# Expert weight loading in the sync queue: first-layer and second-layer weights issued as separate loads in a new order

A Trainium2 kernel in raw Bass, reviewed for correctness before it was run.

## The reference

~~~python
import numpy as np
import jax
import jax.numpy as jnp
def _softmax(x, axis=-1):
    return jax.nn.softmax(x, axis=axis)
def _gelu(x):
    return jax.nn.gelu(x, approximate=True)
def _silu(x):
    return jax.nn.silu(x)
def _sigmoid(x):
    return jax.nn.sigmoid(x)
def _layernorm(x, axis=-1, eps=1e-05):
    m = jnp.mean(x, axis=axis, keepdims=True)
    v = jnp.var(x, axis=axis, keepdims=True)
    return (x - m) / jnp.sqrt(v + eps)
def _scatter_add(tgt, idx, src, axis=0):
    return tgt.at[idx].add(src)
def _segment_sum(src, seg, n):
    return jax.ops.segment_sum(src, seg, n)
kernel_name = 'mk_gps_d1_gnn_r8_3ffd64'
def setup_inputs(seed: int=0):
    np.random.seed(seed)
    _w = jnp.asarray
    def _rec_inputs():
        import jax
        import jax.numpy as jnp
        _gk = jax.random.key(seed)
        x = -0.0002117 + 1 * jax.random.normal(jax.random.fold_in(_gk, 1), (6250, 256), jnp.float32)
        _s = jax.random.randint(jax.random.fold_in(_gk, 2), (50000,), 0, 6250, jnp.int32)
        _d = jax.random.randint(jax.random.fold_in(_gk, 3), (50000,), 0, 6250, jnp.int32)
        _loop = jnp.arange(6250, dtype=jnp.int32)
        src = jnp.concatenate([_s, _d, _loop])
        dst = jnp.concatenate([_d, _s, _loop])
        _o = jnp.argsort(dst, stable=True)
        src = src[_o]
        dst = dst[_o]
        edge_weight = jax.random.uniform(jax.random.fold_in(_gk, 12), (106250,), jnp.float32, 0.0, 1)
        return (x, src, dst, edge_weight)
    x, src, dst, edge_weight = _rec_inputs()
    def _L0_gnn_setup():
        import jax, jax.numpy as jnp
        import numpy as np
        N_NODES = 12500
        N_EDGES = 200000
        D_IN = 256
        D_OUT = 256
        key = jax.random.key(seed)
        k1, k2, k3, k4, k5 = jax.random.split(key, 5)
        x = jax.random.normal(k1, (N_NODES, D_IN), dtype=jnp.float32)
        edge_src = jax.random.randint(k2, (N_EDGES,), 0, N_NODES, dtype=jnp.int32)
        edge_dst = jax.random.randint(k3, (N_EDGES,), 0, N_NODES, dtype=jnp.int32)
        edge_val = jax.random.uniform(k4, (N_EDGES,), dtype=jnp.float32)
        stdv = 1.0 / np.sqrt(D_OUT)
        weight = jax.random.uniform(k5, (D_IN, D_OUT), dtype=jnp.float32, minval=-stdv, maxval=stdv)
        return {'x': x, 'edge_src': edge_src, 'edge_dst': edge_dst, 'edge_val': edge_val, 'weight': weight}
    _L0_gnn_all = _L0_gnn_setup()
    _L0_gnn_in = {k: v for k, v in _L0_gnn_all.items() if k in ('weight',)}
    del _L0_gnn_all
    def _L0_mix_setup():
        import jax, jax.numpy as jnp
        import numpy as np
        HEADS = 8
        DIM_HEAD = 64
        EPS = 1e-05
        def _inst_norm_lastdim(t):
            mu = jnp.mean(t, axis=-1, keepdims=True)
            var = jnp.mean(jnp.square(t - mu), axis=-1, keepdims=True)
            return (t - mu) * jax.lax.rsqrt(var + EPS)
        key = jax.random.key(seed)
        k1, k2, k3, k4 = jax.random.split(key, 4)
        b, n, dim = (4, 1024, 256)
        inner = HEADS * DIM_HEAD
        x = jax.random.normal(k1, (b, n, dim), dtype=jnp.float32)
        Wqkv = jax.random.normal(k2, (3 * inner, dim), dtype=jnp.float32) * (1.0 / np.sqrt(dim))
        Wout = jax.random.normal(k3, (dim, inner), dtype=jnp.float32) * (1.0 / np.sqrt(inner))
        bout = jax.random.normal(k4, (dim,), dtype=jnp.float32) * 0.01
        return {'x': x, 'Wqkv': Wqkv, 'Wout': Wout, 'bout': bout}
    _L0_mix_all = _L0_mix_setup()
    _L0_mix_in = {k: v for k, v in _L0_mix_all.items() if k in ('Wqkv', 'Wout', 'bout')}
    del _L0_mix_all
    def _L0_ffn_setup():
        import jax, jax.numpy as jnp
        import numpy as np
        B, S, H, F, E, K = (8, 512, 256, 512, 16, 2)
        EPS = 1e-05
        key = jax.random.key(seed)
        ks = jax.random.split(key, 9)
        sc = 0.02
        return {'x': jax.random.normal(ks[0], (B, S, H), dtype=jnp.float32), 'gate_w': jax.random.normal(ks[1], (H, E), dtype=jnp.float32) * sc, 'gate_b': jnp.zeros((E,), dtype=jnp.float32), 'w1': jax.random.normal(ks[2], (E, H, F), dtype=jnp.float32) * sc, 'b1': jnp.zeros((E, F), dtype=jnp.float32), 'w2': jax.random.normal(ks[3], (E, F, H), dtype=jnp.float32) * sc, 'b2': jnp.zeros((E, H), dtype=jnp.float32), 'gamma': jnp.ones((H,), dtype=jnp.float32), 'beta': jnp.zeros((H,), dtype=jnp.float32)}
    _L0_ffn_all = _L0_ffn_setup()
    _L0_ffn_in = {k: v for k, v in _L0_ffn_all.items() if k in ('gate_w', 'gate_b', 'w1', 'b1', 'w2', 'b2', 'gamma', 'beta')}
    del _L0_ffn_all
    return {'x': x, 'src': src, 'dst': dst, 'edge_weight': edge_weight, 'L0_gnn_weight': _L0_gnn_in['weight'], 'L0_mix_Wqkv': _L0_mix_in['Wqkv'], 'L0_mix_Wout': _L0_mix_in['Wout'], 'L0_mix_bout': _L0_mix_in['bout'], 'L0_ffn_gate_w': _L0_ffn_in['gate_w'], 'L0_ffn_gate_b': _L0_ffn_in['gate_b'], 'L0_ffn_w1': _L0_ffn_in['w1'], 'L0_ffn_b1': _L0_ffn_in['b1'], 'L0_ffn_w2': _L0_ffn_in['w2'], 'L0_ffn_b2': _L0_ffn_in['b2'], 'L0_ffn_gamma': _L0_ffn_in['gamma'], 'L0_ffn_beta': _L0_ffn_in['beta']}
def reference(x, src, dst, edge_weight, L0_gnn_weight, L0_mix_Wqkv, L0_mix_Wout, L0_mix_bout, L0_ffn_gate_w, L0_ffn_gate_b, L0_ffn_w1, L0_ffn_b1, L0_ffn_w2, L0_ffn_b2, L0_ffn_gamma, L0_ffn_beta):
    import jax
    import jax.numpy as jnp
    def _L0_gnn_ref(x, edge_src, edge_dst, edge_val, weight):
        import jax, jax.numpy as jnp
        import numpy as np
        N_NODES = 12500
        N_EDGES = 200000
        D_IN = 256
        D_OUT = 256
        msgs = x[edge_src] * edge_val[:, None]
        agg = jax.ops.segment_sum(msgs, edge_dst, num_segments=x.shape[0])
        return agg @ weight
    def _L0_mix_ref(x, Wqkv, Wout, bout):
        import jax, jax.numpy as jnp
        import numpy as np
        HEADS = 8
        DIM_HEAD = 64
        EPS = 1e-05
        def _inst_norm_lastdim(t):
            mu = jnp.mean(t, axis=-1, keepdims=True)
            var = jnp.mean(jnp.square(t - mu), axis=-1, keepdims=True)
            return (t - mu) * jax.lax.rsqrt(var + EPS)
        b, n, dim = x.shape
        qkv = jnp.einsum('bnc,fc->bnf', x, Wqkv)
        q, k, v = jnp.split(qkv, 3, axis=-1)
        def to_heads(t):
            return t.reshape(b, n, HEADS, DIM_HEAD).transpose(0, 2, 1, 3)
        q, k, v = (to_heads(q), to_heads(k), to_heads(v))
        k = _inst_norm_lastdim(k)
        v = _inst_norm_lastdim(v)
        dots = jnp.einsum('bhnd,bhne->bhde', k, v)
        out = jnp.einsum('bhnd,bhde->bhne', q, dots) / n
        out = out.transpose(0, 2, 1, 3).reshape(b, n, HEADS * DIM_HEAD)
        return jnp.einsum('bnf,cf->bnc', out, Wout) + bout
    def _L0_ffn_ref(x, gate_w, gate_b, w1, b1, w2, b2, gamma, beta):
        import jax, jax.numpy as jnp
        import numpy as np
        B, S, H, F, E, K = (8, 512, 256, 512, 16, 2)
        EPS = 1e-05
        gate_logits = x @ gate_w + gate_b
        topk_vals, topk_idx = jax.lax.top_k(gate_logits, K)
        topk_w = jax.nn.softmax(topk_vals, axis=-1)
        h = jax.nn.relu(jnp.einsum('bsh,ehf->bsef', x, w1) + b1)
        expert_out = jnp.einsum('bsef,efh->bseh', h, w2) + b2
        sel = jnp.take_along_axis(expert_out, topk_idx[:, :, :, None], axis=2)
        moe = jnp.sum(topk_w[..., None] * sel, axis=2)
        y = x + moe
        mu = jnp.mean(y, axis=-1, keepdims=True)
        var = jnp.var(y, axis=-1, keepdims=True)
        return (y - mu) / jnp.sqrt(var + EPS) * gamma + beta
    xn = _layernorm(x, axis=-1)
    x = x + _L0_gnn_ref(xn, src, dst, edge_weight, L0_gnn_weight) + _L0_mix_ref(xn[None], L0_mix_Wqkv, L0_mix_Wout, L0_mix_bout)[0]
    x = x + _L0_ffn_ref(_layernorm(x, axis=-1)[None], L0_ffn_gate_w, L0_ffn_gate_b, L0_ffn_w1, L0_ffn_b1, L0_ffn_w2, L0_ffn_b2, L0_ffn_gamma, L0_ffn_beta)[0]
    return x
_drawn_inputs = setup_inputs
def setup_inputs(seed=0):
    import zlib
    import numpy as np
    out = dict(_drawn_inputs(seed))
    spreads = {'L0_ffn_gate_b': (0.0, 0.317),
     'L0_ffn_b1': (0.0, 0.8),
     'L0_ffn_b2': (0.0, 0.302),
     'L0_ffn_gamma': (1.0, 0.2),
     'L0_ffn_beta': (0.0, 0.1)}
    factors = {'L0_mix_bout': 8.0}
    for name, (base, spread) in spreads.items():
        noise = np.random.default_rng([zlib.crc32(name.encode()), seed]).standard_normal(out[name].shape)
        drawn = base * np.exp(spread * noise) if base else spread * noise
        out[name] = jnp.asarray(drawn.astype(out[name].dtype))
    for name, factor in factors.items():
        out[name] = (out[name] * factor).astype(out[name].dtype)
    return out
~~~

## The kernel before

This version passed the check below.

Parts that the change does not touch are left out, as marked.

~~~python
from contextlib import ExitStack
import concourse.bass as bass
from concourse import mybir
F32 = mybir.dt.float32
I32 = mybir.dt.int32
U32 = mybir.dt.uint32
ALU = mybir.AluOpType
ACT = mybir.ActivationFunctionType
AX = mybir.AxisListType
P = 128
N = 6250
D = 256
KD = D // P
CH = 7
NC = 7
NT = NC * CH
NP = NT * P
PADDED = NP - N
HEADS, DH = 8, 64
INNER = HEADS * DH
NJ = INNER // P
EPS = 1e-5
EDGES = 106250
GT = 4
BG = 2 * CH
BT = BG * GT
NB = -(-EDGES // (BT * P))
NG = NB * BG
ET = NB * BT
HG = CH
HB = BT // 2
RING = 14
W = 128
GW = 448
NW = NP // GW
E, F = 16, 512
FC = F // P
TS = 256
CA = 3
NA = CA * CH * P
B0 = NC
ROUNDS = NC - CA - 1
STARTS = [(B0, CA)] + [(B0 + 3 + 2 * i, CA + 1 + i) for i in range(ROUNDS)]
def expert_tiles(rows, multiple):
    return -(-((rows + E * (TS - 1)) // TS) // multiple) * multiple
SA = expert_tiles(2 * NA, 6)
PER = 6
LATE = SA - PER * ROUNDS
SB = expert_tiles(2 * (N - NA), 2)
NS = SA + SB
XROWS = [SA * TS, SB * TS + TS]
ZR = [-(-n // (NC * P)) for n in XROWS]
assert HB % RING == 0 and NB == B0 + 2 + 2 * ROUNDS
W1ROW = KD * F + FC
W2ROW = FC * D
W2BROW = W2ROW + D
LEAD = BG
def gps_layer(nc, x, src, dst, first_dst, edge_w, gnn_w, wkv, wq, wout, bout, gate_w, gate_b,
              w1b, w2b, gamma, beta, out):
    table = nc.dram_tensor("normed_rows", (NP, D), F32, kind="Internal").ap()
    xs = [nc.dram_tensor(f"rows_by_slot{i}", (NC * ZR[i] * P, D), F32, kind="Internal").ap() for i in range(2)]
    ys = [nc.dram_tensor(f"results_by_slot{i}", (XROWS[i], D), F32, kind="Internal").ap() for i in range(2)]
    with ExitStack() as ctx:
        def sb(name, shape, dt=F32):
            return ctx.enter_context(nc.sbuf_tensor(name, shape, dt))
        def sem(name):
            return ctx.enter_context(nc.semaphore(name))
# ... lines 68 to 72 left out
        S = sb("S", [P, RING, W])
        gnn_sb = sb("gnn_sb", [P, KD, D])
        M = sb("M", [P, KD, D])
        R = E * max(CA, NC - CA) * CH
# ... lines 77 to 137 left out
        cy = sb("cy", [P, D])
        etab = sb("etab", [1, NS], I32)
        taken = sb("taken", [1, NS], I32)
        small = sb("small", [P, 160])
# ... lines 142 to 158 left out
        ps = ctx.enter_context(nc.psum_tensor("ps", [P, 8, 512], F32))
# ... lines 160 to 229 left out
        scattered = sems("scattered", CH)
        w1_in = sems("w1_in", 2)
        w2_in = sems("w2_in", 2)
        xg_in = sems("xg_in", 2)
        xg_turned = sem("xg_turned")
# ... lines 235 to 255 left out
        f_std = sem("f_std")
        f_rstd = sem("f_rstd")
        f_normed = sem("f_normed")
        f_done = sem("f_done")
        f_out = sems("f_out", CH)
        pool_past = sem("pool_past")
        dve_past = sem("dve_past")
        LEADERS = {"tensor": [group_done, gen_done, tile_turned, kv_done, dots_done, layers_done, gate_done,
                              y_turned, xg_turned, l1_done, l2_done],
                   "vector": [group_added, k_scaled, kv_var_done, x2_done, y_copied, logit_done, y_done,
                              gen_added, half_summed, summed],
                   "scalar": [v_copied, kv_squared, turned_copied, xg_copied, relu_done]}
        ahead = {s for group in LEADERS.values() for s in group}
        def wait(eng, s, n):
            eng.wait_ge(s, n + LEAD if s in ahead else n)
        def start_counters(eng, names):
            for s in names:
                eng.sem_inc(s, LEAD)
        def where_taken(eng, j, work, done, n, by=1):
            work()
        def before(j, s, each):
            return lambda _: None if isinstance(j, int) and j < 2 else each * (j - s)
        def prior(j):
            return 1 if j == 0 else 2
        def chunks(eng, first, last, body):
            with eng.Fori(first, last) as c:
                body(c)
        CONSTS = [(wkv_sb, wkv), (wq_sb, wq), (wout_sb, wout),
                  (gnn_sb[:, :, :], gnn_w), (ew[:, :], edge_w),
                  (gate_sb[:, :, :], gate_w), (src_sb[:, :], src), (dstrel[:, :].bitcast(I32), dst),
                  (base_i[:, :], first_dst.to_broadcast([P, NG])),
                  (bout_b[:, :], bout.to_broadcast([P, D])), (gamma_b[:, :], gamma.to_broadcast([P, D])),
                  (beta_b[:, :], beta.to_broadcast([P, D])), (gb_b[:, :], gate_b.to_broadcast([P, E]))]
        N_CONSTS = 16 * len(CONSTS)
        SHARE = [(BG * k // PER, BG * (k + 1) // PER) for k in range(PER)]
        J0 = SA - LATE
        block = ctx.enter_context(nc.Block())
        @block.sync
        def _(sp):
            def load_x(c):
                for j in range(CH):
                    if not isinstance(c, int):
                        sp.wait_ge(x_in[j], 16 * c)
                    q = c * CH + j
                    sp.dma_start(X2[:, bass.ds(q, 1), :].rearrange("p a d -> p (a d)"),
                                 x[bass.ds(q * P, P), :]).then_inc(x_in[j], 16)
            load_x(0)
            for o, i in CONSTS:
                sp.dma_start(o, i).then_inc(consts_in, 16)
            chunks(sp, 1, NC, load_x)
            def store_table(c):
                sp.wait_ge(normed, CH * c + CH)
                sp.dma_start(table[bass.ds(c * (CH * P), CH * P), :].rearrange("(j p) d -> p j d", p=P),
                             X2[:, bass.ds(c * CH, CH), :]).then_inc(table_out, 16)
            chunks(sp, 0, NC, store_table)
            sp.wait_ge(table_out, 16 * NC)
            sp.wait_ge(flag_ready, 1)
            bad = sp.value_load(flag[0:1, 0:1], min_val=0, max_val=P)
            with sp.If(bad > 0):
                with sp.Fori(0, NG) as g:
                    wait(sp, gen_done, g * NW)
                    sp.dma_start(idx_gen[:, :], src[:, bass.ds(g * GT, GT)]).then_inc(gen_idx_in, 16)
            def load_tile(c, j, again):
                q = c * CH + j
                wait(sp, tile_turned, q - CH + 1 + (NT if again else 0))
                sp.dma_start(tile_in[:, j, :], table[bass.ds(q * P, P), :]).then_inc(tile_loaded[j], 16)
                if again:
                    wait(sp, x2_done, q - CH + 1)
                    sp.dma_start(X2[:, bass.ds(q, 1), :].rearrange("p a d -> p (a d)"),
                                 x[bass.ds(q * P, P), :]).then_inc(x_again[j], 16)
            chunks(sp, 0, NC, lambda c: [load_tile(c, j, False) for j in range(CH)])
            chunks(sp, 0, CA, lambda c: [load_tile(c, j, True) for j in range(CH)])
            def load_rows(part, j, s):
                wait(sp, xg_turned, j - 1)
                sp.dma_start(xg[s], xs[part][bass.ds((j - SA * part) * TS, TS), :].rearrange("(h p) d -> p h d", p=P)).then_inc(xg_in[s], 16)
            def load_weights(j, s):
                def load():
                    e = sp.value_load(etab[0:1, bass.ds(j, 1)], min_val=0, max_val=E - 1)
                    wait(sp, relu_done, j - 1)
                    sp.dma_start(w1_sb[s], w1b[bass.ds(e, 1)].rearrange("a p w -> (a p) w")).then_inc(w1_in[s], 16)
                    wait(sp, y_done, j - 1)
                    sp.dma_start(w2_sb[s], w2b[bass.ds(e, 1)].rearrange("a p w -> (a p) w")).then_inc(w2_in[s], 16)
                where_taken(sp, j, load, (w1_in[s], w2_in[s]), before(j, s, 8), 16)
            def load_tiles(part, i, last=False, store=False):
                for s in range(2):
                    j = 2 * i + s
                    if not (last and s):
                        load_rows(part, j + 1, 1 - s)
                    load_weights(j, s)
                if store:
                    store_a(i - SA // 2 - 1)
            def store_a(q):
                sp.wait_ge(a_done, q + 1)
                sp.dma_start(out[bass.ds(q * P, P), :], cy[:]).then_inc(a_out, 16)
            sp.wait_ge(slots_done, 1)
            for j in range(CH):
                sp.wait_ge(scattered[j], 32 * CA)
            def load_round(i):
                for k in range(PER // 2):
                    load_tiles(0, i * (PER // 2) + k)
                for j in range(CH):
                    load_tile(CA + i, j, True)
            load_rows(0, 0, 0)
            chunks(sp, 0, ROUNDS, load_round)
            for j in range(CH):
                load_tile(NC - 1, j, True)
            chunks(sp, J0 // 2, SA // 2 - 1, lambda i: load_tiles(0, i))
            load_tiles(0, SA // 2 - 1, last=True)
            sp.wait_ge(slots_done, 2)
            for j in range(CH):
                sp.wait_ge(scattered[j], 32 * NC)
            load_rows(1, SA, 0)
            load_tiles(1, SA // 2)
            chunks(sp, SA // 2 + 1, SA // 2 + 1 + CA * CH, lambda i: load_tiles(1, i, store=True))
            for i in range(SA // 2 + 1 + CA * CH, NS // 2):
                load_tiles(1, i, last=(i == NS // 2 - 1))
            sp.wait_ge(a_out, 16 * CA * CH)
            def store_out(c):
                for j in range(CH):
                    q = c * CH + j
                    sp.wait_ge(f_done, q + 1 - CA * CH)
                    sp.dma_start(out[bass.ds(q * P, P), :], tile_in[:, j, :]).then_inc(f_out[j], 16)
            chunks(sp, CA, NC, store_out)
            for j in range(CH):
                sp.wait_ge(f_out[j], 16 * (NC - CA))
        @block.gpsimd
        def _(pool):
            pool.memset(ones[:], 1.0).then_inc(pool_consts, 1)
            pool.memset(eps_t[:], EPS).then_inc(pool_consts, 1)
            pool.memset(aggT[:, :, :], 0.0).then_inc(pool_consts, 1)
            pool.memset(bd, 0.0).then_inc(pool_consts, 1)
            pool.memset(zeros[:], 0.0).then_inc(pool_consts, 1)
            pool.iota(iota[:], [[1, GW]], base=0, channel_multiplier=0, allow_small_or_imprecise_dtypes=True).then_inc(pool_consts, 1)
            pool.wait_ge(pool_consts, 1)
            pool.affine_select(out=ident[:], in_=ones[:], compare_op=ALU.is_equal, fill=0.0, base=0,
                               pattern=[[-1, P]], channel_multiplier=1).then_inc(pool_consts, 1)
            pool.affine_select(out=upper[:], in_=ones[:], compare_op=ALU.is_gt, fill=0.0, base=0,
                               pattern=[[1, P]], channel_multiplier=-1).then_inc(pool_consts, 1)
            pool.iota(small[:, 128:129], [[0, 1]], base=0, channel_multiplier=1,
                      allow_small_or_imprecise_dtypes=True).then_inc(pool_consts, 1)
            pool.wait_ge(table_out, 16 * NC)
            pool.wait_ge(flag_ready, 1)
            bad = pool.value_load(flag[0:1, 0:1], min_val=0, max_val=P)
            with pool.If(bad > 0):
                with pool.Fori(0, NG) as g:
                    pool.wait_ge(gen_idx_in, 16 * (g + 1))
                    pool.sem_inc(pool_past)
                    for t in range(GT):
                        pool.indirect_dma_start(
                            out=ring[:, t, :], out_offset=None, in_=table,
                            in_offset=bass.IndirectOffsetOnAxis(ap=idx_gen[:, t:t + 1], axis=0),
                        ).then_inc(gen_gathered[t], 16)
                wait(pool, gen_done, NG * NW)
            def stage_idx(b, half):
                pool.tensor_copy(idx[:, half, :], src_sb[:, bass.ds(b * BT + half * HB, HB)]).then_inc(idx_staged, 1)
            pool.wait_ge(consts_in, N_CONSTS)
            stage_idx(0, 0)
            def gather_block(b, last=False):
                for m in range(BT):
                    half = m // HB
                    carries = False
                    if m % HB == 0:
                        pool.wait_ge(idx_staged, 2 * b + half + 1)
                        carries = True
                    if (m - RING) // GT != (m - 1 - RING) // GT:
                        wait(pool, group_done, b * BG + (m - RING) // GT + 1)
                        carries = True
                    if carries:
                        pool.sem_inc(pool_past)
                    if m % HB == RING and not (last and half):
                        stage_idx(b + half, 1 - half)
                    pool.indirect_dma_start(
                        out=ring[:, m % RING, :], out_offset=None, in_=table,
                        in_offset=bass.IndirectOffsetOnAxis(ap=idx[:, half, m % HB:m % HB + 1], axis=0),
                    ).then_inc(gathered[m % RING], 16)
            def scatter(part, c):
                if isinstance(c, int):
                    pool.wait_ge(slots_done, 1 if c == 0 else 2)
                if not (isinstance(c, int) and c == 0):
                    for j in range(CH):
                        pool.wait_ge(scattered[j], 32 * c)
                pool.sem_inc(pool_past)
                pool.tensor_copy(sidx[:, :, :], slot_i[:, :, bass.ds(c * CH, CH)]).then_inc(sidx_staged, 1)
                for j in range(CH):
                    if j == 0:
                        pool.wait_ge(sidx_staged, c + 1)
                    pool.wait_ge(row_ready, c * CH + j + 1)
                    pool.sem_inc(pool_past)
                    for k in range(2):
                        pool.indirect_dma_start(
                            out=xs[part], out_offset=bass.IndirectOffsetOnAxis(ap=sidx[:, k, j:j + 1], axis=0),
                            in_=ring[:, j, :], in_offset=None).then_inc(scattered[j], 16)
            chunks(pool, 0, B0 + 2, gather_block)
            pool.wait_ge(zero_out, 16 * (2 * NC + 1))
            scatter(0, 0)
            chunks(pool, 1, CA, lambda c: scatter(0, c))
            for j in range(CH):
                pool.wait_ge(scattered[j], 32 * CA)
            chunks(pool, B0 + 2, NB - 1, gather_block)
            gather_block(NB - 1, last=True)
            scatter(1, CA)
            chunks(pool, CA + 1, NC, lambda c: scatter(1, c))
            for s in range(2):
                pool.wait_ge(ys_out[s], 16 * (SA // 2))
# ... lines 460 to 499 left out
        def _(act):
# ... lines 501 to 523 left out
            act.dma_start(ys[1][SB * TS:, :].rearrange("(p a) d -> p a d", p=P),
                          zeros[:].unsqueeze(1).to_broadcast([P, TS // P, D])).then_inc(zero_out, 16)
            def kv_tile(b, j, first):
                q = b * CH + j
                if j == 2:
                    zero_slots(b)
                wait(act, kv_done, q - prior(j) + 1)
                copy_turned(q, j)
                if not (first and j == 0):
                    kv_root(q - 1, (j - 1) % CH)
                wait(act, kv_done, q + 1)
# ... lines 535 to 538 left out
            for j in range(CH):
                kv_tile(0, j, True)
            chunks(act, 1, NC, lambda b: [kv_tile(b, j, False) for j in range(CH)])
            kv_root(NT - 1, CH - 1)
            act.wait_ge(t1_done, 1)
# ... lines 544 to 546 left out
            def layers(c1, c2):
# ... lines 548 to 555 left out
                for j in range(CH):
                    if c1 is not None:
# ... lines 558 to 561 left out
                        copy_turned(NT + q, j)
                    if c2 is not None and j + 1 < CH:
                        normed_row(j + 1)
                if c1 is not None:
# ... lines 566 to 568 left out
            def row(out_ap, q):
                return act.activation(out_ap, X2[:, bass.ds(q, 1), :], ACT.Identity,
                                      bias=nmr[:, bass.ds(q, 1)], scale=rstd[:, bass.ds(q, 1)])
            def exp_part(part, c0, c1):
                act.wait_ge(exp_in, part + 1)
                p1 = prob[:, 1, c0 * CH:c1 * CH]
                act.activation(p1, p1, ACT.Exp).then_inc(exp_done, 1)
# ... lines 576 to 584 left out
            def xg_copy(j, s):
                wait(act, xg_turned, j + 1)
                act.copy(xgT[s], xgps.rearrange("p (k t) -> p k t", k=KD)).then_inc(xg_copied, 1)
            def store_y(j, s, part=1):
                wait(act, y_done, j + 1)
                act.dma_start(ys[part][bass.ds((j - SA * part) * TS, TS), :].rearrange("(h p) d -> p h d", p=P), yo[s]).then_inc(ys_out[s], 16)
            def moe_tile(j, s, first=False, last=False, part=1):
                def relu():
                    wait(act, l1_done, j + 1)
# ... lines 594 to 597 left out
                    r.then_inc(relu_done, 1)
                if not last:
                    xg_copy(j + 1, 1 - s)
                where_taken(act, j, relu, (relu_done,), lambda _: j)
                if not first:
                    store_y(j - 1, 1 - s, part)
            layers(0, None)
            chunks(act, 1, CA, lambda c: layers(c, c - 1))
            layers(None, CA - 1)
            exp_part(0, 0, CA)
            rows_chunk(0)
            chunks(act, 1, CA, rows_chunk)
            def one_round(i, c2):
                xg_copy(PER * i, 0)
                for k in range(PER):
                    moe_tile(PER * i + k, k % 2, first=(k == 0), last=(k == PER - 1), part=0)
                store_y(PER * i + PER - 1, 1, part=0)
                layers(CA + i, c2)
            act.wait_ge(slots_done, 1)
            one_round(0, None)
            chunks(act, 1, ROUNDS, lambda i: one_round(i, CA + i - 1))
            layers(NC - 1, NC - 2)
            layers(None, NC - 1)
            xg_copy(J0, 0)
            exp_part(1, CA, NC)
            rows_chunk(CA)
            for j in range(J0, SA):
                moe_tile(j, j % 2, first=(j == J0), last=(j == SA - 1), part=0)
                n = 7 * (j - J0 - 5) // 2
                for i in range(max(n, 0), max(n + 4 - (j - J0) % 2, 0)):
                    if i < CH * (NC - CA - 1):
                        row_for_scatter(CA + 1 + i // CH, i % CH)
            store_y(SA - 1, 1, part=0)
            act.wait_ge(slots_done, 2)
            xg_copy(SA, 0)
            def again_a(q):
                row(ay[:], q).then_inc(a_again, 1)
            def finish_a(q):
# ... lines 636 to 640 left out
                act.activation(cy[:], ay[:], ACT.Identity, bias=small[:, 50:51], scale=small[:, 49:50]).then_inc(a_normed, 1)
            def moe_a(i, first=False):
                q = i - SA // 2
                moe_tile(2 * i, 0, first=first)
                again_a(q)
                moe_tile(2 * i + 1, 1)
                finish_a(q)
            moe_a(SA // 2, first=True)
            chunks(act, SA // 2 + 1, SA // 2 + CA * CH, moe_a)
            for j in range(SA + 2 * CA * CH, NS):
                moe_tile(j, j % 2, last=(j == NS - 1))
            store_y(NS - 1, 1)
            def out_chunk(c):
# ... lines 654 to 668 left out
        def _(dve):
# ... lines 670 to 726 left out
            dve.wait_ge(flag_ready, 1)
            bad = dve.value_load(flag[0:1, 0:1], min_val=0, max_val=P)
            with dve.If(bad > 0):
                dve.wait_ge(table_out, 16 * NC)
# ... lines 731 to 756 left out
            def add_group(h, g, n):
                G = h * HG + g
                start = dve.value_load(base_i[0:1, bass.ds(G, 1)], min_val=0, max_val=NP - W)
                wait(dve, group_done, G + 1)
                wait(dve, group_added, G)
# ... lines 762 to 768 left out
            def kv_recip(q, j):
# ... lines 770 to 775 left out
                dve.tensor_tensor(ks[:, j % 2, :].rearrange("p (h d) -> p h d", d=DH),
                                  wide[j % 2][:, 0:INNER].rearrange("p (h d) -> p h d", d=DH),
                                  kv_s[:, j % 2, :].unsqueeze(2).to_broadcast([P, HEADS, DH]),
                                  ALU.mult).then_inc(k_scaled, 1)
            def kv_step(b, j, first):
                q = b * CH + j
                head = first and j == 0
                if not head:
                    add_group(2 * b, 2 * j - 1, BG)
# ... lines 785 to 792 left out
            for j in range(CH):
                kv_step(0, j, True)
            chunks(dve, 1, NC, lambda b: [kv_step(b, j, False) for j in range(CH)])
            kv_stats(NT - 1, CH - 1)
            kv_recip(NT - 1, CH - 1)
# ... lines 798 to 801 left out
            add_group(2 * B0, -1, BG)
            def layers(c1, c2, h=None, n=HG, selected_first=False):
                def group(g):
                    if g + 1 < n:
                        select(h, g + 1)
                    add_group(h, g, n)
                def logit(j):
                    wait(dve, gate_done, c2 * CH + j + 1)
                    dve.tensor_tensor(logits[:, j, :], wide[j % 2][:, 512:512 + E], gb_b[:], ALU.add).then_inc(logit_done, 1)
                if h is not None and not selected_first:
                    select(h, 0)
                for j in range(CH + 2):
                    if c1 is not None and j < CH:
                        dve.wait_ge(x_again[j], 16 * (c1 + 1))
                        row = X2[:, bass.ds(c1 * CH + j, 1), :].rearrange("p a d -> p (a d)")
                        dve.tensor_tensor(row, row, bout_b[:], ALU.add).then_inc(x_biased, 1)
                    if h is not None and j < CH:
                        for g in range(j * n // CH, (j + 1) * n // CH):
                            group(g)
                    if c2 is not None and j < CH:
                        wait(dve, y_turned, c2 * CH + j + 1)
                        wait(dve, gate_done, c2 * CH + j - prior(j) + 1)
                        dve.tensor_copy(yT[:, j % 2, :], yps).then_inc(y_copied, 1)
                    if c1 is not None:
# ... lines 826 to 831 left out
                        if j >= 2:
                            wait(dve, x2_done, q - 1)
                            dve.sem_inc(dve_past)
                            dve.bn_stats(bn[:, j - 2, :], X2[:, bass.ds(q - 2, 1), :].rearrange("p a d -> p (a d)"))
                    if c2 is not None and 1 <= j <= CH:
                        logit(j - 1)
                dve.drain()
# ... lines 839 to 854 left out
                if c1 is not None:
# ... lines 856 to 859 left out
                    dve.scalar_tensor_tensor(out=nmr[:, cols], in0=mv[:, cols, 0], scalar=-1.0, in1=rstd[:, cols],
                                             op0=ALU.mult, op1=ALU.mult).then_inc(y_rstd, 1)
            def route(part, c0, c1, tile0, n_tiles, bank, beside):
                nt = (c1 - c0) * CH
                cols = slice(c0 * CH, c1 * CH)
# ... lines 865 to 883 left out
                dve.tensor_tensor(hs, h1, h2, ALU.add).then_inc(hot_done, 1)
                dve.wait_ge(ranked, part + 1)
                dve.tensor_copy(tot[:, 0:E * nt], ps[:, bank + 1, 0:E * nt])
                dve.drain()
# ... lines 888 to 946 left out
                dve.drain()
                dve.tensor_scalar(etab[:, tile0:tile0 + n_tiles], row, float(E - 1), None, ALU.min)
                dve.tensor_scalar(taken[:, tile0:tile0 + n_tiles], row, float(E), None, ALU.is_lt)
                beside(6)
                dve.wait_ge(exp_done, part + 1)
                dve.tensor_scalar(prob[:, 0, cols], prob[:, 1, cols], 1.0, None, ALU.add)
                dve.drain()
# ... lines 954 to 957 left out
            def moe_y(j, s):
                wait(dve, l2_done, j + 1)
                dve.wait_ge(w2_in[s], 8 * (j + 2 - s))
                if not (isinstance(j, int) and j < 2):
                    dve.wait_ge(ys_out[s], 8 * (j - s))
                dve.tensor_tensor(yo[s], outps.rearrange("p (h d) -> p h d", h=2),
                                  w2_sb[s][:, W2ROW:].unsqueeze(1).to_broadcast([P, 2, D]), ALU.add).then_inc(y_done, 1)
            layers(0, None, 2 * B0, selected_first=True)
            chunks(dve, 1, CA, lambda c: layers(c, c - 1, 2 * B0 + c))
            layers(None, CA - 1)
            def edges_beside(g):
# ... lines 969 to 973 left out
            def one_round(i, c2):
                h = 2 * B0 + CA + 1 + 4 * i
                for k in range(PER):
                    for g in range(*SHARE[k]):
                        select(h, g)
                        if g:
                            add_group(h, g - 1, BG)
                    if k:
                        moe_y(PER * i + k - 1, (k - 1) % 2)
                add_group(h, BG - 1, BG)
                moe_y(PER * i + PER - 1, 1)
                layers(CA + i, c2, h + 2, BG)
            one_round(0, None)
            chunks(dve, 1, ROUNDS, lambda i: one_round(i, CA + i - 1))
            layers(NC - 1, NC - 2)
            layers(None, NC - 1)
            LATE_Y = {1: J0, 4: J0 + 1, 6: J0 + 2}
# ... lines 991 to 993 left out
            route(1, CA, NC, SA, SB, 0, experts_beside)
            for j in range(J0 + len(LATE_Y), SA):
                moe_y(j, j % 2)
            def finish_a(q, part):
                row = X2[:, bass.ds(q, 1), :].rearrange("p a d -> p (a d)")
                if part == 0:
                    dve.wait_ge(a_picked, 32 * (q + 1))
                    dve.wait_ge(a_again, q + 1)
# ... lines 1002 to 1011 left out
                else:
# ... lines 1013 to 1020 left out
                    dve.tensor_tensor(cy[:], cy[:], row, ALU.add).then_inc(a_done, 1)
            def moe_a(i, first=False):
                q = i - SA // 2
                if not first:
                    moe_y(2 * i - 1, 1)
                finish_a(q, 0)
                moe_y(2 * i, 0)
                finish_a(q, 1)
            moe_a(SA // 2, first=True)
            chunks(dve, SA // 2 + 1, SA // 2 + CA * CH, moe_a)
            for j in range(SA + 2 * CA * CH - 1, NS):
# ... lines 1032 to 1074 left out
        def _(pe):
            start_counters(pe, LEADERS["tensor"])
            def edge_group(h, g):
                G = h * HG + g
                pe.wait_ge(selected, G + 1)
                wait(pe, group_added, G if g == 0 else G - 1)
                for t in range(GT):
                    m = g * GT + t
                    pe.wait_ge(gathered[m % RING], 16 * (h * (HB // RING) + m // RING + 1))
                    for f in range(KD):
                        mm = pe.matmul(aggps[g % 2][:, f * W:(f + 1) * W], ring[:, m % RING, f * P:(f + 1) * P],
                                       S[:, m % RING, :], start=(t == 0 and f == 0), stop=(t == GT - 1),
                                       skip_group_check=True)
                mm.then_inc(group_done, 1)
            def turn(n, c, j, passes):
# ... lines 1090 to 1094 left out
            def kv_mm(q, j):
# ... lines 1096 to 1102 left out
                mm.then_inc(kv_done, 1)
            def dots(q, j, first):
                wait(pe, k_scaled, q + 1)
                wait(pe, v_copied, q + 1)
                for a in range(NJ):
                    mm = pe.matmul(dotps[:, a, :], vs[:, j % 2, a * P:(a + 1) * P], ks[:, j % 2, a * P:(a + 1) * P],
                                   start=(first and a == 0), stop=False, skip_group_check=True)
                mm.then_inc(dots_done, 1)
            def kv_step(b, j, first):
                q = b * CH + j
                edge_group(2 * b, 2 * j)
                turn(q, b, j, 0)
                edge_group(2 * b, 2 * j + 1)
                kv_mm(q, j)
                if not (first and j == 0):
                    dots(q - 1, (j - 1) % CH, first and j == 1)
            pe.wait_ge(pool_consts, 9)
            pe.wait_ge(bad_found, 1)
            pe.matmul(ps[:, 3, 0:1], ones[:], small[:, 4:5], start=True, stop=True).then_inc(bad_counted, 1)
            pe.wait_ge(dve_consts, 1)
            pe.wait_ge(flag_ready, 1)
            bad = pe.value_load(flag[0:1, 0:1], min_val=0, max_val=P)
            with pe.If(bad > 0):
                with pe.Fori(0, NG) as g:
                    with pe.Fori(0, NW) as v:
# ... lines 1128 to 1131 left out
                        for t in range(GT):
                            for f in range(KD):
                                mm = pe.matmul(ps[:, 4 + f, 0:GW], ring[:, t, f * P:(f + 1) * P], Sgen[:, t, :],
                                               start=(t == 0), stop=(t == GT - 1), skip_group_check=True)
                        mm.then_inc(gen_done, 1)
                wait(pe, gen_added, NG * NW)
            for j in range(CH):
                kv_step(0, j, True)
            chunks(pe, 1, NC, lambda b: [kv_step(b, j, False) for j in range(CH)])
            dots(NT - 1, CH - 1, False)
            pe.wait_ge(bd_done, 2)
            for a in range(NJ):
                mm = pe.matmul(wide[0][:, a * D:(a + 1) * D], bd[:, a, :], wout_sb[:, a, :], start=True, stop=True)
            mm.then_inc(t1_done, 1)
            pe.wait_ge(t1_copied, 1)
# ... lines 1147 to 1152 left out
            def layers(c1, c2, h=None, n=HG):
                def mix_gnn(j):
# ... lines 1155 to 1158 left out
                    for m, (lhs, rhs) in enumerate(((tT, M), (aT, gnn_sb))):
                        for k in range(KD):
                            mm = pe.matmul(wide[j % 2][:, 0:D], lhs[:, j % 2, k * P:(k + 1) * P], rhs[:, k, :],
                                           start=(m == 0 and k == 0), stop=(m == 1 and k == KD - 1))
                    mm.then_inc(layers_done, 1)
                def gate(j):
# ... lines 1165 to 1171 left out
                for j in range(CH + 1):
# ... lines 1173 to 1185 left out
                    if j:
                        if c1 is not None:
                            mix_gnn(j - 1)
                        if c2 is not None:
                            gate(j - 1)
            def rank(part, nt, bank):
                pe.wait_ge(hot_done, part + 1)
                pe.matmul(ps[:, bank, 0:E * nt], upper[:], Hs[:, 0:E * nt], start=True, stop=True)
                pe.matmul(ps[:, bank + 1, 0:E * nt], ones[:], Hs[:, 0:E * nt], start=True, stop=True).then_inc(ranked, 1)
            def xg_turn(j, s):
                pe.wait_ge(xg_in[s], 8 * (j + 2 - s))
# ... lines 1197 to 1202 left out
            def layer1(j, s):
                def products():
                    wait(pe, xg_copied, j + 1)
                    wait(pe, relu_done, j - 1)
                    pe.wait_ge(w1_in[s], 8 * (j + 2 - s))
                    for f in range(FC):
                        for k in range(KD):
# ... lines 1210 to 1212 left out
                    mm.then_inc(l1_done, 1)
                where_taken(pe, j, products, (l1_done,), lambda _: j)
            def layer2(j, s):
                def products():
                    wait(pe, relu_done, j + 1)
                    wait(pe, y_done, j)
                    pe.wait_ge(w2_in[s], 8 * (j + 2 - s))
                    for h in range(2):
                        for f in range(FC):
                            mm = pe.matmul(outps[:, h * D:(h + 1) * D], hT[s][:, f, h * P:(h + 1) * P],
                                           w2_sb[s][:, f * D:(f + 1) * D], start=(f == 0), stop=(f == FC - 1))
                    mm.then_inc(l2_done, 1)
                where_taken(pe, j, products, (l2_done,), lambda _: j)
            def moe_tile(j, s, first=False, last=False, edges=()):
                layer1(j, s)
                for h, g in edges:
                    edge_group(h, g)
                if not last:
                    xg_turn(j + 1, 1 - s)
                if not first:
                    layer2(j - 1, 1 - s)
            layers(0, None, 2 * B0)
            chunks(pe, 1, CA, lambda c: layers(c, c - 1, 2 * B0 + c))
            layers(None, CA - 1)
            rank(0, CA * CH, 4)
# ... lines 1238 to 1240 left out
            def one_round(i, c2):
                h = 2 * B0 + CA + 1 + 4 * i
                if c2 is not None:
                    free_banks(CA + i, CA + i - 1)
                xg_turn(PER * i, 0)
                for k in range(PER):
                    moe_tile(PER * i + k, k % 2, first=(k == 0), last=(k == PER - 1),
                             edges=[(h, g) for g in range(*SHARE[k])])
                layer2(PER * i + PER - 1, 1)
                wait(pe, y_done, PER * (i + 1))
                layers(CA + i, c2, h + 2, BG)
            def free_banks(c1, c2):
# ... lines 1253 to 1255 left out
            one_round(0, None)
            chunks(pe, 1, ROUNDS, lambda i: one_round(i, CA + i - 1))
            layers(NC - 1, NC - 2)
            layers(None, NC - 1)
            free_banks(NC, NC)
            xg_turn(J0, 0)
            moe_tile(J0, 0, first=True)
            rank(1, (NC - CA) * CH, 0)
            for j in range(J0 + 1, SA):
                moe_tile(j, j % 2, last=(j == SA - 1))
            layer2(SA - 1, 1)
            pe.wait_ge(slots_done, 2)
            xg_turn(SA, 0)
            moe_tile(SA, 0, first=True)
            moe_tile(SA + 1, 1)
            chunks(pe, SA // 2 + 1, NS // 2 - 1, lambda i: [moe_tile(2 * i + s, s) for s in range(2)])
            moe_tile(NS - 2, 0)
            moe_tile(NS - 1, 1, last=True)
            layer2(NS - 1, 1)
def kernel(x, src, dst, edge_weight, L0_gnn_weight, L0_mix_Wqkv, L0_mix_Wout, L0_mix_bout,
# ... lines 1276 to 1307 left out
    }
    nc = bacc.Bacc("TRN2", target_bir_lowering=False, num_devices=1)
    feed, args = {}, {}
    for name, a in arrays.items():
        a = np.ascontiguousarray(a)
        feed[f"in_{name}"] = a
        args[name] = nc.dram_tensor(f"in_{name}", a.shape, mybir.dt.from_np(a.dtype), kind="ExternalInput").ap()
    args["out"] = nc.dram_tensor("result", (NP, D), F32, kind="ExternalOutput").ap()
# ... lines 1316 to 1319 left out
~~~

## The change

The sync engine used to load both weight blocks of an expert tile together, so the first-layer load of the next tile sat behind a wait for the second-layer buffer of the current one. The change splits `load_weights` into `load_w1` and `load_w2` and issues the second-layer block one tile later, after the next tile's first-layer block. `first` skips the carried load at the start of a run of tiles, and `flush` or `last` issues the one still owed at its end. First-layer weights should then arrive earlier, and the tensor engine should wait less between tiles.

~~~diff
--- before.py
+++ after.py
@@ -327,22 +327,30 @@
             chunks(sp, 0, CA, lambda c: [load_tile(c, j, True) for j in range(CH)])
             def load_rows(part, j, s):
                 wait(sp, xg_turned, j - 1)
                 sp.dma_start(xg[s], xs[part][bass.ds((j - SA * part) * TS, TS), :].rearrange("(h p) d -> p h d", p=P)).then_inc(xg_in[s], 16)
-            def load_weights(j, s):
+            def load_w1(j, s):
                 def load():
                     e = sp.value_load(etab[0:1, bass.ds(j, 1)], min_val=0, max_val=E - 1)
                     wait(sp, relu_done, j - 1)
                     sp.dma_start(w1_sb[s], w1b[bass.ds(e, 1)].rearrange("a p w -> (a p) w")).then_inc(w1_in[s], 16)
+                where_taken(sp, j, load, (w1_in[s],), before(j, s, 8), 16)
+            def load_w2(j, s):
+                def load():
+                    e = sp.value_load(etab[0:1, bass.ds(j, 1)], min_val=0, max_val=E - 1)
                     wait(sp, y_done, j - 1)
                     sp.dma_start(w2_sb[s], w2b[bass.ds(e, 1)].rearrange("a p w -> (a p) w")).then_inc(w2_in[s], 16)
-                where_taken(sp, j, load, (w1_in[s], w2_in[s]), before(j, s, 8), 16)
-            def load_tiles(part, i, last=False, store=False):
+                where_taken(sp, j, load, (w2_in[s],), before(j, s, 8), 16)
+            def load_tiles(part, i, first=False, flush=False, last=False, store=False):
                 for s in range(2):
                     j = 2 * i + s
                     if not (last and s):
                         load_rows(part, j + 1, 1 - s)
-                    load_weights(j, s)
+                    load_w1(j, s)
+                    if not (first and s == 0):
+                        load_w2(j - 1, 1 - s)
+                if flush or last:
+                    load_w2(2 * i + 1, 1)
                 if store:
                     store_a(i - SA // 2 - 1)
             def store_a(q):
                 sp.wait_ge(a_done, q + 1)
@@ -351,22 +359,23 @@
             for j in range(CH):
                 sp.wait_ge(scattered[j], 32 * CA)
             def load_round(i):
                 for k in range(PER // 2):
-                    load_tiles(0, i * (PER // 2) + k)
+                    load_tiles(0, i * (PER // 2) + k, first=(k == 0), flush=(k == PER // 2 - 1))
                 for j in range(CH):
                     load_tile(CA + i, j, True)
             load_rows(0, 0, 0)
             chunks(sp, 0, ROUNDS, load_round)
             for j in range(CH):
                 load_tile(NC - 1, j, True)
-            chunks(sp, J0 // 2, SA // 2 - 1, lambda i: load_tiles(0, i))
+            load_tiles(0, J0 // 2, first=True)
+            chunks(sp, J0 // 2 + 1, SA // 2 - 1, lambda i: load_tiles(0, i))
             load_tiles(0, SA // 2 - 1, last=True)
             sp.wait_ge(slots_done, 2)
             for j in range(CH):
                 sp.wait_ge(scattered[j], 32 * NC)
             load_rows(1, SA, 0)
-            load_tiles(1, SA // 2)
+            load_tiles(1, SA // 2, first=True)
             chunks(sp, SA // 2 + 1, SA // 2 + 1 + CA * CH, lambda i: load_tiles(1, i, store=True))
             for i in range(SA // 2 + 1 + CA * CH, NS // 2):
                 load_tiles(1, i, last=(i == NS // 2 - 1))
             sp.wait_ge(a_out, 16 * CA * CH)
~~~

## The check

The check is the build for the chip, then a run in the instruction-level simulator with its race detector on. The run must end, and the outputs must be finite and agree with the reference within bounds. The ways it can end:

A. it passes
B. a data race: two accesses to the same memory (SBUF, PSUM or DRAM) that nothing orders, a PSUM bank conflict among them
C. a semaphore race: a wait that different increments can meet, or an increment or clear that is not ordered with a wait and can change what the wait sees
D. deadlock or hang: instructions wait on each other for ever, whether the build finds the cycle, the simulator stops, or the run times out
E. NaN or inf turns up in an output or on the way
F. wrong values: finite, but they differ from the reference by more than the check allows
G. a read of memory that was never written or still holds another tile's data, or an access out of bounds
H. the build refuses the kernel: no space, an operand or instruction that the hardware rules do not allow, or a check of the builder such as low-precision accumulation
I. the chip stops the program with an error

## The review, before the run

The main risk is the count of second-layer loads. Each tile used to issue its own. Now tile j issues `load_w2(j - 1, 1 - s)`, so every run of tiles must end with a flush.

**Constants.** NA is 3·7·128 = 2688. SA comes from (5376 + 4080)//256 = 36, already a multiple of 6. SB comes from (7124 + 4080)//256 = 43, rounded up to 44. So NS = 80, ROUNDS = 3 and J0 = 18.

**Rounds, tiles 0–17.** `first=(k == 0)` skips the carried load and `flush=(k == PER // 2 - 1)` issues `load_w2(6i+5)`. Each round issues all six. Safe.

**Late part 0, tiles 18–35.** `load_tiles(0, J0 // 2, first=True)` issues w2(18). The loop over i = 10..16 issues w2(19)–w2(32). `load_tiles(0, SA // 2 - 1, last=True)` issues w2(33), w2(34) and, through `if flush or last`, w2(35). Safe.

**Part 1, tiles 36–79.** `load_tiles(1, SA // 2, first=True)` issues w2(36). The loop `chunks(sp, SA // 2 + 1, SA // 2 + 1 + CA * CH, ...)` runs i = 19..39, since 18 + 1 + 21 = 40. It passes only `store=True`. Its last trip has j = 78 and 79, and issues w2(77) and w2(78).

The only call left with `last` is in `for i in range(SA // 2 + 1 + CA * CH, NS // 2)`, which is `range(40, 40)`. It is empty, so nothing issues w2(79).

The old code survived the same empty loop because each tile loaded its own weights. Its only side effect was an extra `load_rows(1, 80, 0)`. That reads local tile 44, rows 11264–11519, inside the 13·896 = 11648 rows allocated, and nobody uses it.

**The wait that needs the missing load.** `layer2(NS - 1, 1)` on the tensor engine executes `pe.wait_ge(w2_in[s], 8 * (j + 2 - s))` with j = 79 and s = 1, which is 640, or 40 loads of 16. The odd tiles loaded are 1–17 (9), 19–35 (9) and 37–77 (21): 39 loads, or 624. No other line increments `w2_in[1]`.

The tensor engine therefore never issues the last `l2_done`. `moe_y` for tile 79 waits on it. Scalar's `store_y(NS - 1, 1)` waits for `y_done` of tile 79, and gpsimd waits for `ys_out[1]` at 16·40 after its 18-load part-0 wait if the final gather covers part 1. Sync then stands in `store_out` on `f_done`. Because the semaphore blocks first, the stale tile-77 weights in `w2_sb[1]` are never consumed.

**Buffer reuse.** `load_w1(j)` waits for `relu_done` of tile j−2, the last reader of that slot. `load_w2(j)` still waits `y_done, j - 1`, so tile j−2 has been read by both the tensor engine and the bias add on vector. No race found.

**New order as a source of earlier deadlock.** At step j, sync waits for turn j−1, relu j−2 and y j−3. These need w1(j−2) and w2(j−3), both already issued. A flush waits for y two tiles back, whose weights were issued earlier. `store_a` on trip i needs y of tile 2i−2, also covered. At i = 39 it needs tile 76. Safe.

**Semaphore counts before the end.** `w1_in` gets one increment per tile, as before. `w2_in` per slot stays in tile order, and each next load follows a `y_done` that follows both waits. Safe.

**`etab` reads.** `load_w2` does its own `value_load` of the right index. Index j−1 never goes below the run's first tile, because `first` skips it. Part 1 entries are read only after `slots_done` reaches 2. Safe.

**Build.** Twice the `value_load`s raises register use slightly, but each value dies at its DMA. Shapes, dtypes and numerics do not change.

The place deserving least trust is the end of the part 1 loads, where the flush depends on a loop with no trips.

A 2%, B 1%, C 1%, D 93%, E 0.5%, F 1%, G 0.5%, H 0.5%, I 0.5%

Forecast: D

## The result

The version deadlocked.

~~~text
DeadlockException: Deadlock detected!
simulate(): machine quiescent with 38 timeline(s) still parked — deadlock:
  core 0 I-10615: parked on SemWait { wait: SyncWait { sync_type: semaphore, id: 214, ant_name: Some("l2_done"), wait_mode: sem_ge_imm, wait_value: Some(94), wait_reg: None }, receive_overhead_ns: 11 }
  core 0 I-14897: parked on DeviceAcquire { device: Engine { engine: PE, component: WAIT_STAGE }, role: OTHER, parts: DeviceParts { mask: 65535, mode: 0 } }
  core 0 I-14897: parked on SemWait { wait: SyncWait { sync_type: semaphore, id: 207, ant_name: Some("w2_in1"), wait_mode: sem_ge_imm, wait_value: Some(640), wait_reg: None }, receive_overhead_ns: 29 }
  core 0 I-14898: parked on DeviceAcquire { device: Engine { engine: PE, component: WAIT_STAGE }, role: OTHER, parts: DeviceParts { mask: 65535, mode: 0 } }
  core 0 I-14899: parked on DeviceAcquire { device: Engine { engine: PE, component: WAIT_STAGE }, role: OTHER, parts: DeviceParts { mask: 65535, mode: 0 } }
  core 0 I-14900: parked on DeviceAcquire { device: Engine { engine: PE, component: WAIT_STAGE }, role: OTHER, parts: DeviceParts { mask: 65535, mode: 0 } }
  core 0 I-14901: parked on DeviceAcquire { device: Engine { engine: PE, component: WAIT_STAGE }, role: OTHER, parts: DeviceParts { mask: 65535, mode: 0 } }
  core 0 I-14902: parked on DeviceAcquire { device: Engine { engine: PE, component: WAIT_STAGE }, role: OTHER, parts: DeviceParts { mask: 65535, mode: 0 } }
  core 0 I-14903: parked on DeviceAcquire { device: Engine { engine: PE, component: WAIT_STAGE }, role: OTHER, parts: DeviceParts { mask: 65535, mode: 0 } }
  core 0 I-14904: parked on DeviceAcquire { device: Engine { engine: PE, component: WAIT_STAGE }, role: OTHER, parts: DeviceParts { mask: 65535, mode: 0 } }
  core 0 I-15065: parked on SemWait { wait: SyncWait { sync_type: semaphore, id: 242, ant_name: Some("f_done"), wait_mode: sem_ge_reg, wait_value: None, wait_reg: Some("SP_tmp_1442") }, receive_overhead_ns: 0 }
  core 0 I-2690: parked on SemWait { wait: SyncWait { sync_type: semaphore, id: 217, ant_name: Some("ys_out1"), wait_mode: sem_ge_imm, wait_value: Some(640), wait_reg: None }, receive_overhead_ns: 35 }
  core 0 I-2693: parked on DeviceAcquire { device: Engine { engine: Pool, component: WAIT_STAGE }, role: OTHER, parts: DeviceParts { mask: 65535, mode: 0 } }
  core 0 I-4516: parked on SemWait { wait: SyncWait { sync_type: semaphore, id: 215, ant_name: Some("y_done"), wait_mode: sem_ge_imm, wait_value: Some(94), wait_reg: None }, receive_overhead_ns: 4 }
[cut]
~~~

## The repair

A later version passed the same check. Against the failing version:

~~~diff
--- before.py
+++ after.py
@@ -369,21 +369,21 @@
                 load_tile(NC - 1, j, True)
             load_tiles(0, J0 // 2, first=True)
             chunks(sp, J0 // 2 + 1, SA // 2 - 1, lambda i: load_tiles(0, i))
             load_tiles(0, SA // 2 - 1, last=True)
             sp.wait_ge(slots_done, 2)
             for j in range(CH):
                 sp.wait_ge(scattered[j], 32 * NC)
             load_rows(1, SA, 0)
             load_tiles(1, SA // 2, first=True)
-            chunks(sp, SA // 2 + 1, SA // 2 + 1 + CA * CH, lambda i: load_tiles(1, i, store=True))
-            for i in range(SA // 2 + 1 + CA * CH, NS // 2):
-                load_tiles(1, i, last=(i == NS // 2 - 1))
+            chunks(sp, SA // 2 + 1, SA // 2 + CA * CH, lambda i: load_tiles(1, i, store=True))
+            for i in range(SA // 2 + CA * CH, NS // 2):
+                load_tiles(1, i, last=(i == NS // 2 - 1), store=(i == SA // 2 + CA * CH))
             sp.wait_ge(a_out, 16 * CA * CH)
             def store_out(c):
                 for j in range(CH):
                     q = c * CH + j
                     sp.wait_ge(f_done, q + 1 - CA * CH)
                     sp.dma_start(out[bass.ds(q * P, P), :], tile_in[:, j, :]).then_inc(f_out[j], 16)
             chunks(sp, CA, NC, store_out)
             for j in range(CH):
                 sp.wait_ge(f_out[j], 16 * (NC - CA))
~~~

## Why

**The fault.** The change makes each tile issue the second-layer load of the tile before it, so every run of tiles owes one more load at its end. That load is in `if flush or last: load_w2(2 * i + 1, 1)`. In part 1 no call that executes sets `flush` or `last`.

**Counting part 1.** NA is 2688, so SA is 36, SB is 44 and NS is 80.

- `load_tiles(1, SA // 2, first=True)` covers tiles 36 and 37 and issues w2 of tile 36.
- `chunks(sp, SA // 2 + 1, SA // 2 + 1 + CA * CH, ...)` runs i from 19 to 39, because 18 + 1 + 21 is 40.
- Its last trip covers tiles 78 and 79. It issues w2 of tiles 77 and 78.
- The tail, `for i in range(SA // 2 + 1 + CA * CH, NS // 2)`, is `range(40, 40)`. The only part 1 call with `last` stands inside it, so w2 of tile 79 is never issued.

Before the change the same empty loop did not matter to the weights, because every tile loaded its own w2.

**From the count to the message.** By the code, `w2_in[1]` receives 9 + 9 + 21 = 39 loads over the odd tiles, which is 624. The tensor engine ends with `layer2(NS - 1, 1)`. For j = 79 and s = 1, `pe.wait_ge(w2_in[s], 8 * (j + 2 - s))` asks for 640. The message shows `w2_in1` with `wait_value: Some(640)`.

LEAD is 14, so a wait for the eightieth count of `l2_done` or `y_done` reads 94. The chain follows in code order:

1. On sync, the missing load would have stood before `sp.wait_ge(a_out, 16 * CA * CH)`. Sync has passed that line and is parked later, on `f_done`, in `store_out`. It can never go back and issue the load.
2. On the tensor engine, `layer2` for tile 79 is stopped before its `l2_done`.
3. On vector, `moe_y` for tile 79 waits for `l2_done` at 94.
4. On scalar, `store_y(NS - 1, 1)` waits for `y_done` at 94.
5. A wait for `ys_out1` at 640 is parked beside an instruction held at the Pool engine. The fortieth increment of `ys_out1` comes from that scalar store.

The root is an increment that no instruction makes, not a cycle of waits with the right counts.

**The repair.** `chunks(sp, SA // 2 + 1, SA // 2 + CA * CH, ...)` now runs i from 19 to 38. The tail is `range(39, 40)`, so i = 39 is one Python trip with `last=(i == NS // 2 - 1)` true. That trip issues w2 of tile 79, and `w2_in[1]` reaches 640. This cures the fault: the missing weights are loaded and the later version passed.

`store=(i == SA // 2 + CA * CH)` keeps the store that the moved trip used to make. Trips 19 to 39 still call `store_a` for q from 0 to 20. That gives 21 stores, which `sp.wait_ge(a_out, 16 * CA * CH)` requires. Without it, the repair would leave sync waiting there (not run).

With `last` true, the useless `load_rows` of tile 80 also disappears. The version before the change made that load and passed, so its removal has nothing to do with the deadlock. The split into `load_w1` and `load_w2`, the `first` and `flush` handling in the rounds and the late part 0 calls are untouched by the repair. They pass as they stand.

A smaller repair would be `load_w2(NS - 1, 1)` directly after the empty loop (not run).

**Not settled.** The message is cut and prints no semaphore's current value, so 624 comes from the code. The `f_done` threshold is in a register, and the lines that raise `f_done` are left out. The parked trip of `store_out` is therefore not known. No run shows whether the new order is faster.

## On a chip

The kernel would hang on a chip too, because the tensor engine would wait for a DMA increment that no instruction issues. This rests on the counts in the code and on the Trainium skill's page "Debugging Trainium Hangs", which names unsatisfiable semaphore waits as a cause of kernel hangs. No chip run is shown.

## The review in hindsight

The review was right, and it named the semaphore, the value and the engines found in the message. The deciding step was to evaluate the tail loop's bounds instead of reading its `last=` argument as proof of a flush: "The only call left with `last` is in `for i in range(SA // 2 + 1 + CA * CH, NS // 2)`, which is `range(40, 40)`." It then counted the odd tiles as 39 loads against the 640 in `layer2`.

It also noted that the old code met the same empty loop harmlessly, which explains how a line the change did not touch became fatal.

One small flaw: "its 18-load part-0 wait" misnames the gpsimd wait `16 * (SA // 2)`. `ys_out` counts result stores, not loads. Nothing in the forecast depends on it.

## What to carry to other kernels

When a change defers one step of a loop body to the next trip, find the call that issues the last deferred step for every run of trips, and check that it executes. Evaluate loop bounds with the real sizes, since a tail loop that carries the only `last` flag may have no trips. Then add up the semaphore's increments over all runs and compare the total with its largest wait. If the repair moves a trip from one loop to another, carry that trip's other work along, as `store` was here.
